# Residual add of images 1 to 13 moved from the accumulating DMA to the Vector engine

A Trainium2 kernel in raw Bass, reviewed for correctness before it was run.

## The reference

~~~python
import numpy as np
import jax
import jax.numpy as jnp
def _softmax(x, axis=-1):
    return jax.nn.softmax(x, axis=axis)
def _gelu(x):
    return jax.nn.gelu(x, approximate=True)
def _silu(x):
    return jax.nn.silu(x)
def _sigmoid(x):
    return jax.nn.sigmoid(x)
def _layernorm(x, axis=-1, eps=1e-05):
    m = jnp.mean(x, axis=axis, keepdims=True)
    v = jnp.var(x, axis=axis, keepdims=True)
    return (x - m) / jnp.sqrt(v + eps)
def _scatter_add(tgt, idx, src, axis=0):
    return tgt.at[idx].add(src)
def _segment_sum(src, seg, n):
    return jax.ops.segment_sum(src, seg, n)
kernel_name = 'mk_conv_preact_d2_conv_nchw256_r2_5adcac'
def setup_inputs(seed: int=0):
    np.random.seed(seed)
    _w = jnp.asarray
    def _rec_inputs():
        import jax
        import jax.numpy as jnp
        _gk = jax.random.key(seed)
        x = -0.0003929 + 0.9999 * jax.random.normal(jax.random.fold_in(_gk, 1), (16, 128, 32, 32), jnp.float32)
        return x
    x = _rec_inputs()
    def _L0_conv_setup():
        import jax, jax.numpy as jnp
        import numpy as np
        from jax import lax
        BN_EPS = 1e-05
        key = jax.random.key(seed)
        ks = jax.random.split(key, 4)
        B, C1, H, W = (16, 128, 32, 32)
        E, C2, K = (4, 128, 3)
        x = jax.random.normal(ks[0], (B, C1, H, W), dtype=jnp.float32)
        w_route = jax.random.normal(ks[1], (E, C1), dtype=jnp.float32) * 0.02
        b_route = jnp.zeros((E,), dtype=jnp.float32)
        w_experts = jax.random.normal(ks[2], (E, C2, C1, K, K), dtype=jnp.float32) * 0.02
        bn_gamma = jnp.ones((C2,), dtype=jnp.float32)
        bn_beta = jnp.zeros((C2,), dtype=jnp.float32)
        bn_mean = jnp.zeros((C2,), dtype=jnp.float32)
        bn_var = jnp.ones((C2,), dtype=jnp.float32)
        return {'x': x, 'w_route': w_route, 'b_route': b_route, 'w_experts': w_experts, 'bn_gamma': bn_gamma, 'bn_beta': bn_beta, 'bn_mean': bn_mean, 'bn_var': bn_var}
    _L0_conv_all = _L0_conv_setup()
    _L0_conv_in = {k: v for k, v in _L0_conv_all.items() if k in ('w_route', 'b_route', 'w_experts', 'bn_gamma', 'bn_beta', 'bn_mean', 'bn_var')}
    del _L0_conv_all
    def _L1_conv_setup():
        import jax, jax.numpy as jnp
        import numpy as np
        key = jax.random.key(seed)
        kx, kw = jax.random.split(key)
        x = jax.random.normal(kx, (32, 128, 56, 56), dtype=jnp.float32)
        W = jax.random.normal(kw, (128, 128, 3, 3), dtype=jnp.float32)
        return {'x': x, 'W': W}
    _L1_conv_all = _L1_conv_setup()
    _L1_conv_in = {k: v for k, v in _L1_conv_all.items() if k in ('W',)}
    del _L1_conv_all
    return {'x': x, 'L0_conv_w_route': _L0_conv_in['w_route'], 'L0_conv_b_route': _L0_conv_in['b_route'], 'L0_conv_w_experts': _L0_conv_in['w_experts'], 'L0_conv_bn_gamma': _L0_conv_in['bn_gamma'], 'L0_conv_bn_beta': _L0_conv_in['bn_beta'], 'L0_conv_bn_mean': _L0_conv_in['bn_mean'], 'L0_conv_bn_var': _L0_conv_in['bn_var'], 'L1_conv_W': _L1_conv_in['W']}
def reference(x, L0_conv_w_route, L0_conv_b_route, L0_conv_w_experts, L0_conv_bn_gamma, L0_conv_bn_beta, L0_conv_bn_mean, L0_conv_bn_var, L1_conv_W):
    import jax
    import jax.numpy as jnp
    def _L0_conv_ref(x, w_route, b_route, w_experts, bn_gamma, bn_beta, bn_mean, bn_var):
        import jax, jax.numpy as jnp
        import numpy as np
        from jax import lax
        BN_EPS = 1e-05
        pooled = jnp.mean(x, axis=(2, 3))
        routing = jax.nn.sigmoid(pooled @ w_route.T + b_route)
        E, Co, Ci, kh, kw = w_experts.shape
        w = w_experts.reshape(E * Co, Ci, kh, kw)
        pad = kh // 2
        y = lax.conv_general_dilated(x, w, window_strides=(1, 1), padding=[(pad, pad), (pad, pad)], dimension_numbers=('NCHW', 'OIHW', 'NCHW'))
        B, _, Ho, Wo = y.shape
        y = y.reshape(B, E, Co, Ho, Wo)
        out = jnp.einsum('beohw,be->bohw', y, routing)
        inv = bn_gamma / jnp.sqrt(bn_var + BN_EPS)
        out = out * inv[None, :, None, None] + (bn_beta - bn_mean * inv)[None, :, None, None]
        return jax.nn.silu(out)
    def _L1_conv_ref(x, W):
        import jax, jax.numpy as jnp
        import numpy as np
        Wb = jnp.sign(W)
        out = jax.lax.conv_general_dilated(x, Wb, window_strides=(1, 1), padding=((1, 1), (1, 1)), rhs_dilation=(1, 1), dimension_numbers=('NCHW', 'OIHW', 'NCHW'), feature_group_count=1)
        return out
    def _gn(v, G=32, eps=1e-05):
        B_, C_, H_, W_ = v.shape
        g = v.reshape(B_, G, C_ // G, H_, W_)
        m = jnp.mean(g, axis=(2, 3, 4), keepdims=True)
        s = jnp.var(g, axis=(2, 3, 4), keepdims=True)
        return ((g - m) / jnp.sqrt(s + eps)).reshape(v.shape)
    def _ln_c(v, eps=1e-06):
        m = jnp.mean(v, axis=1, keepdims=True)
        s = jnp.var(v, axis=1, keepdims=True)
        return (v - m) / jnp.sqrt(s + eps)
    def _ln_t(v, eps=1e-05):
        m = jnp.mean(v, axis=-1, keepdims=True)
        s = jnp.var(v, axis=-1, keepdims=True)
        return (v - m) / jnp.sqrt(s + eps)
    def _to_tokens(v):
        B_, C_, H_, W_ = v.shape
        return v.reshape(B_, C_, H_ * W_).transpose(0, 2, 1)
    def _from_tokens(t, like):
        B_, C_, H_, W_ = like.shape
        return t.transpose(0, 2, 1).reshape(B_, C_, H_, W_)
    x = x + _L0_conv_ref(_gn(x), L0_conv_w_route, L0_conv_b_route, L0_conv_w_experts, L0_conv_bn_gamma, L0_conv_bn_beta, L0_conv_bn_mean, L0_conv_bn_var)
    x = x + _L1_conv_ref(_gn(x), L1_conv_W)
    return x
_drawn_inputs = setup_inputs
def setup_inputs(seed=0):
    import zlib
    import numpy as np
    out = dict(_drawn_inputs(seed))
    spreads = {'L0_conv_b_route': (0.0, 0.381),
     'L0_conv_bn_gamma': (1.0, 0.2),
     'L0_conv_bn_beta': (0.0, 0.1),
     'L0_conv_bn_mean': (0.0, 0.1),
     'L0_conv_bn_var': (1.0, 0.2)}
    factors = {'L0_conv_w_route': 52.774}
    for name, (base, spread) in spreads.items():
        noise = np.random.default_rng([zlib.crc32(name.encode()), seed]).standard_normal(out[name].shape)
        drawn = base * np.exp(spread * noise) if base else spread * noise
        out[name] = jnp.asarray(drawn.astype(out[name].dtype))
    for name, factor in factors.items():
        out[name] = (out[name] * factor).astype(out[name].dtype)
    return out
~~~

## The kernel before

This version passed the check below.

Parts that the change does not touch are left out, as marked.

~~~python
from contextlib import ExitStack
import numpy as np
import concourse.bass as bass
from concourse import mybir
F32 = mybir.dt.float32
F16 = mybir.dt.float16
I32 = mybir.dt.int32
ALU = mybir.AluOpType
ACT = mybir.ActivationFunctionType
B, C, H, W = 16, 128, 32, 32
E, K = 4, 3
HW = H * W
GSIZE = 4
PH = H + 2
KCO = K * C
BANK = 512
GN_EPS = 1e-5
BN_EPS = 1e-5
ACT_SCALE = 256.0
ROOT_HW = 32.0
TILES, TROWS = H // 4, 4
POINTS = 6
M1, M2, P1, P2, P0, PINF = range(POINTS)
INVERSE_SCALE = -1.0 / 6.0
K_ZERO, K_INF = -1.5, -6.0
G0, G2, G1 = 0, 1, 2
KX_ORDER = (1, 0, 2)
TAP_ORDER = (4, 3, 5, 1, 0, 2, 7, 6, 8)
MID, IN = 0, 1
LAG = 3
CHAINS = B + LAG
LATE = 2
WARM = (9, 8)
P_GAMMA, P_BETA, P_MEAN, P_VAR, P_WROUTE, P_BROUTE, P_COLS = 0, 1, 2, 3, 4, 8, 12
def build(nc, x, w_experts, w_sign, params, out):
    x_v = x.rearrange("b c h w -> b c (h w)")
    out_v = out.rearrange("b c h w -> b c (h w)")
    we_v = w_experts.rearrange("p k e x o -> p k e (x o)")
    x_halves = x.rearrange("b c (s h) w -> b s c (h w)", s=2)
    ws_v = w_sign.rearrange("p y x o -> p (y x o)")
    with ExitStack() as ctx:
        def sb(name, shape, dt=F32):
            return ctx.enter_context(nc.sbuf_tensor(name, shape, dt))
        def psum(name, shape):
            return ctx.enter_context(nc.psum_tensor(name, shape, F32))
        def sem(name):
            return ctx.enter_context(nc.semaphore(name))
        X = sb("X", [C, B * HW])
        we = sb("we", [C, E, K, KCO])
        U = [sb(f"U{p}", [C, K, KCO]) for p in range(2)]
        UM = [sb(f"UM{p}", [C, 4, KCO]) for p in range(2)]
        even = sb("even", [C, 2, KCO])
        xn = [sb(f"xn{p}", [C, PH, W]) for p in range(2)]
        e_rows = sb("e_rows", [C, TILES, TROWS, W])
        f_rows = sb("f_rows", [C, TILES, 2, W])
        V = [sb(f"V{p}", [C, TILES, POINTS, W]) for p in range(2)]
        minus = sb("minus", [C, BANK])
        sums = sb("sums", [C, TILES, 2, W])
        diffs = sb("diffs", [C, TILES, 2, W])
        outer = sb("outer", [C, TILES, 2, W])
        y = [sb(f"y{p}", [C, TILES, TROWS, W]) for p in range(2)]
        hn = sb("hn", [C, HW])
        hi = [sb(f"hi{p}", [C, H, W], F16) for p in range(2)]
        lo = [sb(f"lo{p}", [C, H, W], F16) for p in range(2)]
        ev = [sb(f"ev{p}", [C, HW]) for p in range(2)]
        ws_raw = sb("ws_raw", [C, K * KCO])
        ws = sb("ws", [C, K * KCO], F16)
        prm = sb("prm", [C, P_COLS])
        ones = sb("ones", [C, C])
        gdist = sb("gdist", [C, C], I32)
        gge = sb("gge", [C, C])
        gmat = sb("gmat", [C, C])
        gmat_hw = sb("gmat_hw", [C, C])
        nhalf = sb("nhalf", [C, 2])
        bn_ve = sb("bn_ve", [C, 1])
        bn_rs = sb("bn_rs", [C, 1])
        bn_full = sb("bn_full", [C, 1])
        bn_mscale = sb("bn_mscale", [C, 1])
        bn_shift = sb("bn_shift", [C, 1])
        bn_direct = sb("bn_direct", [C, 1])
        bn_tiles = sb("bn_tiles", [C, 1])
        bshare = sb("bshare", [C, E])
        wroute = sb("wroute", [C, E])
        halves = sb("halves", [C, 2, 6])
        agg = {i: sb(f"agg{i}", [C, 2]) for i in (0, B - 1)}
        junk = {n: sb(f"junk_{n}", [C, HW]) for n in ("mean", "var", "mid")}
        warm_out = sb("warm_out", [C, 1])
        nm = sb("nm", [C, CHAINS, 2])
        var = sb("var", [C, CHAINS, 2])
        dev2 = sb("dev2", [C, CHAINS, 2])
        ve = sb("ve", [C, CHAINS, 2])
        rstd = sb("rstd", [C, CHAINS, 2])
        nbias = sb("nbias", [C, CHAINS, 2])
        ysum = sb("ysum", [C, B])
        zr = sb("zr", [C, B])
        pooled = sb("pooled", [C, B, E])
        th = sb("th", [C, B, E])
        route = sb("route", [C, B, E])
        pb = psum("pb", [C, TILES, 2, W])
        pa = psum("pa", [C, TILES, 2, W])
        pe_ = psum("pe_", [C, TILES, 2, W])
        pc = psum("pc", [C, 2, BANK])
        pd = psum("pd", [C, 2, BANK])
        ps = psum("ps", [C, BANK])
        gnm = ps[:, 0:2 * CHAINS].rearrange("p (c k) -> p c k", k=2)
        gvar = ps[:, 64:64 + 2 * CHAINS].rearrange("p (c k) -> p c k", k=2)
        logits = ps[:, 128:128 + E * B].rearrange("p (i e) -> p i e", e=E)
        x_half_loaded = sem("x_half_loaded")
        x_loaded = [sem(f"x_loaded{i}") for i in range(B)]
        we_loaded = [sem(f"we_loaded{g}") for g in range(K)]
        ws_loaded = sem("ws_loaded")
        prm_loaded = sem("prm_loaded")
        zeroed = sem("zeroed")
        gdist_ready = sem("gdist_ready")
        gge_ready = sem("gge_ready")
        gmat_ready = sem("gmat_ready")
        bn_ve_ready = sem("bn_ve_ready")
        bn_rs_ready = sem("bn_rs_ready")
        bn_ready = sem("bn_ready")
        route_prm_ready = sem("route_prm_ready")
        ws_ready = sem("ws_ready")
        halves_ready = sem("halves_ready")
        agg_ready = sem("agg_ready")
        nm_in_ready = sem("nm_in_ready")
        nm_mid_ready = sem("nm_mid_ready")
        var_in_ready = sem("var_in_ready")
        var_mid_ready = sem("var_mid_ready")
        gnm_ready = sem("gnm_ready")
        dev2_ready = sem("dev2_ready")
        gvar_ready = sem("gvar_ready")
        ve_ready = sem("ve_ready")
        rstd_ready = sem("rstd_ready")
        nbias_ready = sem("nbias_ready")
        zr_ready = sem("zr_ready")
        pooled_ready = sem("pooled_ready")
        logits_ready = sem("logits_ready")
        th_ready = sem("th_ready")
        route_ready = sem("route_ready")
        xn_ready = sem("xn_ready")
        mix_first = sem("mix_first")
        mixed = sem("mixed")
        even_ready = sem("even_ready")
        kernel_ready = sem("kernel_ready")
        e_ready = sem("e_ready")
        f_ready = sem("f_ready")
        v_ready = sem("v_ready")
        direct_ready = sem("direct_ready")
        m_ready = sem("m_ready")
        minus_ready = sem("minus_ready")
        sums_ready = sem("sums_ready")
        outer_ready = sem("outer_ready")
        y_ready = sem("y_ready")
        silu_ready = sem("silu_ready")
        added = [sem("added0"), sem("added1")]
        h_ready = sem("h_ready")
        hi_ready = sem("hi_ready")
        hn_ready = sem("hn_ready")
        lo_ready = sem("lo_ready")
        conv_ready = sem("conv_ready")
        evacuated = sem("evacuated")
        h_stored = [sem("h_stored0"), sem("h_stored1")]
        out_added = [sem("out_added0"), sem("out_added1")]
        out_ready = sem("out_ready")
        stored = sem("stored")
        ND = 1
        DVE_RESIDUAL = (0, B - 2, B - 1)
        def img(i):
            return X[:, i * HW:(i + 1) * HW]
        def flat(ap):
            return ap.rearrange("p a b -> p (a b)")
        def flat3(ap):
            return ap.rearrange("p t k w -> p (t k w)")
        def wait(eng, s, n):
            if n > 0:
                eng.wait_ge(s, n)
        def rank(t):
            return max(t - ND, 0)
        def mixes_before(t):
            return K * (E - 1) * min(t, ND) + (E - 1) * rank(t)
        def firsts_before(t):
            return K * min(t, ND) + rank(t)
        def direct_bank(i):
            return (pc, pd)[i + 2 - ND]
        def cols(c):
            return (IN if c < LAG else MID), (2 if c < B else 1)
        def dma_added_before(i):
            return sum(1 for j in range(i % 2, i, 2) if j not in DVE_RESIDUAL)
        def h_before(i):
            return sum(1 for j in DVE_RESIDUAL if j < i)
        def wait_h(eng, i):
            if i == B - 1:
                eng.wait_ge(h_ready, h_before(i) + 2)
            elif i in DVE_RESIDUAL:
                eng.wait_ge(h_ready, h_before(i) + 1)
            else:
                eng.wait_ge(added[i % 2], 16 * (dma_added_before(i) + 1))
        def silus(i):
            return i + 1 + (i == B - 1)
        def dev2s(c):
            return sum(cols(k)[1] - cols(k)[0] for k in range(c + 1))
        def out_parts(i):
            if i == B - 1:
                return ((BANK, BANK + BANK // 2), (0, BANK), (BANK + BANK // 2, HW))
            return ((0, BANK), (BANK, HW))
        def conv_psum(first, last):
            bank = first // BANK
            if last - first < BANK and last == HW:
                return flat3(pb[:])[:, 0:last - first]
            return pc[:, bank, first - bank * BANK:last - bank * BANK]
        def reach(k, first, last, size):
            return max(first, 1 - k), min(last, size + 1 - k)
        block = ctx.enter_context(nc.Block())
        @block.sync
        def _(sp):
            def load(i):
                sp.dma_start(img(i), x_v[i, :, :]).then_inc(x_loaded[i], 16)
            def load_row(slot, row):
                sp.dma_start(we[:, :, slot, :], we_v[:, row, :, :]).then_inc(we_loaded[slot], 16)
            sp.dma_start(img(0)[:, 0:BANK], x_halves[0, 0, :, :]).then_inc(x_half_loaded, 16)
            sp.dma_start(img(0)[:, BANK:HW], x_halves[0, 1, :, :]).then_inc(x_loaded[0], 16)
            sp.dma_start(prm[:], params).then_inc(prm_loaded, 16)
            load_row(G1, 1)
            load(1)
            load_row(G0, 0)
            load_row(G2, 2)
            load(2)
            load(3)
            sp.dma_start(ws_raw[:], ws_v).then_inc(ws_loaded, 16)
            for i in range(4, B):
                sp.wait_ge(x_loaded[i - 3], 16)
                load(i)
            for i in range(B - LATE):
                wait_h(sp, i)
                sp.dma_start(out_v[i, :, :], img(i)).then_inc(h_stored[i % 2], 16)
            done = 0
            for i in range(B - LATE, B):
                for first, last in out_parts(i):
                    done += 1
                    sp.wait_ge(out_ready, done)
                    sp.dma_start(out_v[i, :, first:last], img(i)[:, first:last]).then_inc(stored, 16)
            sp.wait_ge(stored, 16 * done)
            for p in range(2):
                sp.wait_ge(out_added[p], 16 * (B - LATE) // 2)
        @block.gpsimd
        def _(pool):
            g = nc.gpsimd
            def power(c):
                a, b = cols(c)
                pool.wait_ge(ve_ready, c + 1)
                g.tensor_tensor(rstd[:, c, a:b], ve[:, c, a:b], nhalf[:, a:b], ALU.pow).then_inc(rstd_ready, 1)
            def residual(i):
                pool.wait_ge(silu_ready, silus(i))
                g.dma_start(img(i), flat3(y[i % 2][:]), accum_op=ALU.add).then_inc(added[i % 2], 16)
            def add_output(i):
                pool.wait_ge(h_stored[i % 2], 16 * (i // 2 + 1))
                pool.wait_ge(evacuated, i + 1)
                g.dma_start(out_v[i, :, :], ev[i % 2][:], accum_op=ALU.add).then_inc(out_added[i % 2], 16)
            g.memset(nhalf[:], -0.5).then_inc(zeroed, 1)
            g.memset(ones[:], 1.0).then_inc(zeroed, 1)
            g.iota(gdist[:], [[GSIZE, C // GSIZE], [0, GSIZE]], base=0, channel_multiplier=-1) \
             .then_inc(gdist_ready, 1)
            for p in range(2):
                g.memset(xn[p][:, 0:PH:PH - 1, :], 0.0).then_inc(zeroed, 1)
            pool.wait_ge(zeroed, 1)
            pool.wait_ge(bn_ve_ready, 1)
            g.tensor_tensor(bn_rs[:], bn_ve[:], nhalf[:, 0:1], ALU.pow).then_inc(bn_rs_ready, 1)
            for c in range(LAG):
                power(c)
            for t in range(ND):
                if t not in DVE_RESIDUAL:
                    residual(t)
            for t in range(1, B + 1):
                power(t + LAG - 1)
                if 0 <= t - 2 < B - LATE:
                    add_output(t - 2)
                if ND <= t < B and t not in DVE_RESIDUAL:
                    residual(t)
        @block.tensor
        def _(pe):
            mm_ = nc.tensor.matmul
            def warm(products):
                for n in range(products):
                    mm_(pd[:, 0, 0:C], ones[:], ones[:], start=True, stop=True)
            def group_means(c):
                a, b = cols(c)
                if b > IN:
                    pe.wait_ge(nm_in_ready, c + 1)
                if a == MID:
                    pe.wait_ge(nm_mid_ready, c - LAG + 1)
                wait(pe, nbias_ready, c)
                wait(pe, zr_ready, min(c, B))
                wait(pe, th_ready, min(c, B))
                mm_(gnm[:, c, a:b], gmat[:], nm[:, c, a:b], start=True, stop=True).then_inc(gnm_ready, 1)
            def group_vars(c):
                a, b = cols(c)
                if b > IN:
                    pe.wait_ge(var_in_ready, c + 1)
                if a == MID:
                    pe.wait_ge(var_mid_ready, c - LAG + 1)
                pe.wait_ge(dev2_ready, dev2s(c))
                mm_(gvar[:, c, a:b], gmat[:], var[:, c, a:b], start=True, stop=False)
                mm_(gvar[:, c, a:b], gmat_hw[:], dev2[:, c, a:b], start=False, stop=True).then_inc(gvar_ready, 1)
            def route_logits(i):
                pe.wait_ge(pooled_ready, i + 1)
                mm_(logits[:, i, :], ones[:], pooled[:, i, :], start=True, stop=True).then_inc(logits_ready, 1)
            def direct_part(i, n, half):
                slot, ky = ((G1, 1), (G0, 0), (G2, 2))[n]
                pe.wait_ge(xn_ready, i + 1)
                pe.wait_ge(mixed, mixes_before(i) + (E - 1) * (n + 1))
                r0, r1 = reach(ky, half * (H // 2), (half + 1) * (H // 2), H)
                rows = direct_bank(i)[:, half, :].rearrange("p (h w) -> p h w", w=W)
                for kx in KX_ORDER:
                    c0, c1 = reach(kx, 0, W, W)
                    mm = mm_(rows[:, r0 - half * (H // 2):r1 - half * (H // 2), c0:c1],
                             U[i % 2][:, slot, kx * C:(kx + 1) * C],
                             xn[i % 2][:, r0 + ky:r1 + ky, c0 + kx - 1:c1 + kx - 1],
                             start=(n == 0 and kx == KX_ORDER[0]), stop=(n == K - 1 and kx == KX_ORDER[-1]))
                if n == K - 1:
                    mm.then_inc(direct_ready, 1)
            def point(t, bank, j, k, weights):
                for n, kx in enumerate(KX_ORDER):
                    c0, c1 = reach(kx, 0, W, W)
                    mm = mm_(bank[:, :, j, c0:c1], weights[:, kx * C:(kx + 1) * C],
                             V[t % 2][:, :, k, c0 + kx - 1:c1 + kx - 1], start=(n == 0), stop=(n == K - 1))
                return mm
            def minus_points(t):
                r = rank(t)
                pe.wait_ge(v_ready, 5 * r + 2)
                wait(pe, minus_ready, r)
                for j, k in enumerate((M1, M2)):
                    pe.wait_ge(kernel_ready, 4 * r + k + 1)
                    mm = point(t, pb, j, k, UM[t % 2][:, k, :])
                mm.then_inc(m_ready, 1)
            def plus_points(t):
                r = rank(t)
                pe.wait_ge(v_ready, 5 * r + 4)
                wait(pe, sums_ready, 2 * r)
                for j, k in enumerate((P1, P2)):
                    pe.wait_ge(kernel_ready, 4 * r + k + 1)
                    mm = point(t, pa, j, k, UM[t % 2][:, k, :])
                mm.then_inc(m_ready, 1)
            def end_points(t):
                r = rank(t)
                pe.wait_ge(v_ready, 5 * r + 5)
                wait(pe, y_ready, 4 * r)
                for j, (k, slot) in enumerate(((P0, G0), (PINF, G2))):
                    mm = point(t, pe_, j, k, U[t % 2][:, slot, :])
                mm.then_inc(m_ready, 1)
            def product(i, part, tap, first, last):
                ky, kx = tap // K, tap % K
                r0, r1 = reach(ky, first // W, last // W, H)
                c0, c1 = reach(kx, 0, W, W)
                rows = conv_psum(first, last).rearrange("p (h w) -> p h w", w=W)
                mm = mm_(rows[:, r0 - first // W:r1 - first // W, c0:c1], ws[:, tap * C:(tap + 1) * C],
                         (hi, lo)[part][i % 2][:, r0 + ky - 1:r1 + ky - 1, c0 + kx - 1:c1 + kx - 1],
                         start=(part == 0 and tap == TAP_ORDER[0]), stop=(part == 1 and tap == TAP_ORDER[-1]))
                if part == 1 and tap == TAP_ORDER[-1]:
                    mm.then_inc(conv_ready, 1)
            def sign_half(i, part, half):
                if half == 0:
                    pe.wait_ge((hi_ready, lo_ready)[part], i + 1)
                    if part == 0:
                        wait(pe, evacuated, min(i, B - LATE))
                for tap in TAP_ORDER:
                    product(i, part, tap, half * BANK, (half + 1) * BANK)
            def sign_conv_last():
# ... lines 367 to 585 left out
        def _(dve):
# ... lines 587 to 706 left out
            def inverse_inner(t):
# ... lines 708 to 718 left out
                if t >= 2:
                    if t - 2 in DVE_RESIDUAL:
                        dve.wait_ge(h_ready, h_before(t - 2) + 1)
                    else:
# ... lines 723 to 794 left out
            for t in range(1, B + 1):
# ... lines 796 to 824 left out
                transform_sums(t + 2)
                if t in DVE_RESIDUAL and ND <= t < B - 1:
                    residual(t)
                transform(t + 2)
# ... lines 829 to 837 left out
def kernel(x, L0_conv_w_route, L0_conv_b_route, L0_conv_w_experts, L0_conv_bn_gamma, L0_conv_bn_beta,
# ... lines 839 to 851 left out
    args = [nc.dram_tensor(n, a.shape, mybir.dt.from_np(a.dtype), kind="ExternalInput").ap() for n, a in arrays.items()]
    out = nc.dram_tensor("out", (B, C, H, W), F32, kind="ExternalOutput").ap()
# ... lines 854 to 857 left out
~~~

## The change

The change sets `DVE_RESIDUAL` to all sixteen images, so that `x + silu(conv)` is always formed by a Vector instruction on the resident copy in `X`. In its loop over `t` the GpSimd queue then keeps only the rstd powers and the accumulating output DMAs. The helpers `wait_h`, `h_before` and `dma_added_before` derive their counts from the tuple, so stores and consumers follow `h_ready` in place of `added`. The aim is to take the fixed latency of a DMA out of the path from SiLU to the second group norm.

~~~diff
--- before.py
+++ after.py
@@ -162,9 +162,9 @@
         out_added = [sem("out_added0"), sem("out_added1")]
         out_ready = sem("out_ready")
         stored = sem("stored")
         ND = 1
-        DVE_RESIDUAL = (0, B - 2, B - 1)
+        DVE_RESIDUAL = tuple(range(B))
         def img(i):
             return X[:, i * HW:(i + 1) * HW]
         def flat(ap):
             return ap.rearrange("p a b -> p (a b)")
~~~

## The check

The check is the build for the chip, then a run in the instruction-level simulator with its race detector on. The run must end, and the outputs must be finite and agree with the reference within bounds. The ways it can end:

A. it passes
B. a data race: two accesses to the same memory (SBUF, PSUM or DRAM) that nothing orders, a PSUM bank conflict among them
C. a semaphore race: a wait that different increments can meet, or an increment or clear that is not ordered with a wait and can change what the wait sees
D. deadlock or hang: instructions wait on each other for ever, whether the build finds the cycle, the simulator stops, or the run times out
E. NaN or inf turns up in an output or on the way
F. wrong values: finite, but they differ from the reference by more than the check allows
G. a read of memory that was never written or still holds another tile's data, or an access out of bounds
H. the build refuses the kernel: no space, an operand or instruction that the hardware rules do not allow, or a check of the builder such as low-precision accumulation
I. the chip stops the program with an error

## The review, before the run

**Counts of the new path.** `h_before(i)` becomes i. `wait_h` asks `h_ready >= i + 1` for images 0 to 14 and 17 for image 15. The Vector loop calls `residual(t)` for `ND <= t < B - 1`, which is 1 to 14. Images 0 and 15 were already Vector residuals and keep their own places. The increments come from one in-order engine, so the waits are unambiguous. `added` is never incremented, and no visible wait on it remains reachable. Safe as far as shown.

**Reuse of `y`.** `inverse_inner(t)` waits `h_ready >= h_before(t - 2) + 1`, which is t - 1. This covers the Vector read of `y[t % 2]` two images back. Safe.

**Deadlock.** At trip t the Vector engine now stops in `residual(t)` between `transform_sums(t + 2)` and `transform(t + 2)`. Image 14 used this place before, but with no transform left behind it. A cycle needs ScalarE to require Vector work queued behind `residual(t)`, such as part of `transform(t + 2)`, before SiLU of image t. The ScalarE body is not shown, so this stays open. On GpSimd, removing a wait cannot add a cycle.

**What the removed DMA also ordered.** `h_stored` has two semaphores for fourteen stores. SP issues `sp.dma_start(out_v[i, :, :], img(i)).then_inc(h_stored[i % 2], 16)` after `wait_h(sp, i)` and never waits for an earlier store. The reader is GpSimd, in `add_output(i)`: `pool.wait_ge(h_stored[i % 2], 16 * (i // 2 + 1))`.

In the old version GpSimd trip t=2 ran `power(4)`, then `add_output(0)`, then `residual(2)`. The accumulating DMA for image 2 was therefore issued only after the wait `h_stored[0] >= 16` had passed. SP's store 2 waited on that DMA through `added[0]`. So store 2 could not increment `h_stored[0]` before the wait for store 0 was met. The same held for every i and i + 2. The exceptions in the old tuple were harmless: image 0 is first of its parity, and images 14 and 15 store through `stored`.

Now store 2 waits only for `h_ready >= 3`, which comes from the Vector engine. Can another path carry GpSimd's wait to h(2)?
- After `add_output(0)`, the next GpSimd compute release is `power(5)`. Chain 5 has image 2 as its MID column (5 - LAG), so it comes after h(2).
- `out_added[0]` protects `ev[0]`, which is next filled by the evacuation of image 2, again after h(2).
- `power(4)` precedes `add_output(0)`, so it carries nothing about the wait.
- `X` holds all images, so nothing visible has to wait for a store in order to reuse `img(0)`.

No ordering is left. Stores 0 and 2 can both be in flight on `h_stored[0]`, and the wait for 16 can be met by a mixture of their increments. The Trainium skill's DMA page says that two DMAs in flight on one semaphore let a wait pass early, and that DMAs on one queue do not complete in order. Real spacing between stores is probably long enough for right values, but a detector that follows ordering need not see an early arrival. The accumulation into `out_v[0]` then also lacks a proven order after store 0.

**Other semaphores.** Final waits on `out_added[p]` for 16·7 and on `stored` for the full count need every increment, so they are unambiguous. Each `x_loaded[i]` belongs to one image.

**Numerics, shapes, space.** The add is fp32 on either path. No tile, bank or index changes, and `h_ready` peaks at 17. Safe.

**Least trust:** `h_stored[i % 2]`, whose two-deep reuse depended on GpSimd issuing `residual(i)` after `add_output(i - 2)`.

A 19, B 8, C 58, D 11, E 1, F 1, G 1, H 1, I 0.

Forecast: C.

## The result

The version failed with a semaphore race.

~~~text
SemaphoreRace: SP (I-91) increments semaphore 171:h_stored0 from 16 to 32 and is not ordered after Pool (I-148)'s wait for it >= 16, which can be met by SP (I-87) (incremented it to 16) and also by this update: on hardware the wait may pass after either.
~~~

## The repair

A later version passed the same check. Against the failing version:

~~~diff
--- before.py
+++ after.py
@@ -152,19 +152,19 @@
         y_ready = sem("y_ready")
         silu_ready = sem("silu_ready")
         added = [sem("added0"), sem("added1")]
         h_ready = sem("h_ready")
         hi_ready = sem("hi_ready")
         hn_ready = sem("hn_ready")
         lo_ready = sem("lo_ready")
         conv_ready = sem("conv_ready")
         evacuated = sem("evacuated")
-        h_stored = [sem("h_stored0"), sem("h_stored1")]
+        h_stored = [sem(f"h_stored{i}") for i in range(B - LATE)]
         out_added = [sem("out_added0"), sem("out_added1")]
         out_ready = sem("out_ready")
         stored = sem("stored")
         ND = 1
         DVE_RESIDUAL = tuple(range(B))
         def img(i):
             return X[:, i * HW:(i + 1) * HW]
         def flat(ap):
             return ap.rearrange("p a b -> p (a b)")
@@ -225,19 +225,19 @@
             load_row(G2, 2)
             load(2)
             load(3)
             sp.dma_start(ws_raw[:], ws_v).then_inc(ws_loaded, 16)
             for i in range(4, B):
                 sp.wait_ge(x_loaded[i - 3], 16)
                 load(i)
             for i in range(B - LATE):
                 wait_h(sp, i)
-                sp.dma_start(out_v[i, :, :], img(i)).then_inc(h_stored[i % 2], 16)
+                sp.dma_start(out_v[i, :, :], img(i)).then_inc(h_stored[i], 16)
             done = 0
             for i in range(B - LATE, B):
                 for first, last in out_parts(i):
                     done += 1
                     sp.wait_ge(out_ready, done)
                     sp.dma_start(out_v[i, :, first:last], img(i)[:, first:last]).then_inc(stored, 16)
             sp.wait_ge(stored, 16 * done)
             for p in range(2):
                 sp.wait_ge(out_added[p], 16 * (B - LATE) // 2)
@@ -246,19 +246,19 @@
             g = nc.gpsimd
             def power(c):
                 a, b = cols(c)
                 pool.wait_ge(ve_ready, c + 1)
                 g.tensor_tensor(rstd[:, c, a:b], ve[:, c, a:b], nhalf[:, a:b], ALU.pow).then_inc(rstd_ready, 1)
             def residual(i):
                 pool.wait_ge(silu_ready, silus(i))
                 g.dma_start(img(i), flat3(y[i % 2][:]), accum_op=ALU.add).then_inc(added[i % 2], 16)
             def add_output(i):
-                pool.wait_ge(h_stored[i % 2], 16 * (i // 2 + 1))
+                pool.wait_ge(h_stored[i], 16)
                 pool.wait_ge(evacuated, i + 1)
                 g.dma_start(out_v[i, :, :], ev[i % 2][:], accum_op=ALU.add).then_inc(out_added[i % 2], 16)
             g.memset(nhalf[:], -0.5).then_inc(zeroed, 1)
             g.memset(ones[:], 1.0).then_inc(zeroed, 1)
             g.iota(gdist[:], [[GSIZE, C // GSIZE], [0, GSIZE]], base=0, channel_multiplier=-1) \
              .then_inc(gdist_ready, 1)
             for p in range(2):
                 g.memset(xn[p][:, 0:PH:PH - 1, :], 0.0).then_inc(zeroed, 1)
             pool.wait_ge(zeroed, 1)
~~~

## Which parts matter

Each of these was run through the same check:

- only the part of the repair at lines 161 to 161 (from `h_stored = [sem("h_stored0"), sem("h_stored1")]`) of the failing version: failed with a semaphore race, as before
- only the part of the repair at lines 234 to 234 (from `sp.dma_start(out_v[i, :, :], img(i)).then_inc(h_stored[i % 2], 16)`) of the failing version: was refused by the build ("IndexError: list index out of range /   line 854, in kernel: build(nc, *args, out) /   line 213, in build: @block.sync")
- only the part of the repair at lines 255 to 255 (from `pool.wait_ge(h_stored[i % 2], 16 * (i // 2 + 1))`) of the failing version: was refused by the build ("IndexError: list index out of range /   line 854, in kernel: build(nc, *args, out) /   line 244, in build: @block.gpsimd")
- the repair without its part at lines 161 to 161 (from `h_stored = [sem("h_stored0"), sem("h_stored1")]`) of the failing version: was refused by the build ("IndexError: list index out of range /   line 854, in kernel: build(nc, *args, out) /   line 213, in build: @block.sync")
- the repair without its part at lines 234 to 234 (from `sp.dma_start(out_v[i, :, :], img(i)).then_inc(h_stored[i % 2], 16)`) of the failing version: failed with a semaphore race, as before
- the repair without its part at lines 255 to 255 (from `pool.wait_ge(h_stored[i % 2], 16 * (i // 2 + 1))`) of the failing version: deadlocked ("DeadlockException: Deadlock detected! / simulate(): machine quiescent with 14 timeline(s) still parked — deadlock: /   core 0 I-158: parked on SemWait { wait: SyncWait { sync_type: semaphore, id: 171, ant_name: Some("h_stored0"), wait_mode: sem_ge_imm, wait_value: Some(32), wait_reg: None }, receive_overhead_ns: 8 }")

## Why

The changed line is `DVE_RESIDUAL = tuple(range(B))`. The fault lies in semaphores whose safe reuse had depended on the old value of that tuple.

Fourteen stores share two semaphores. SP issues `sp.dma_start(out_v[i, :, :], img(i)).then_inc(h_stored[i % 2], 16)` with no direct wait in that loop for an earlier store to land. GpSimd reads the count in `add_output(i)` through `pool.wait_ge(h_stored[i % 2], 16 * (i // 2 + 1))`. On a chip such a count is sound only if store i + 2 cannot increment before store i has landed in full.

In the passing version a loop through GpSimd gave that order:
- In trip t=2 GpSimd issued `power(4)`, `add_output(0)` and then `residual(2)`.
- The DMA in `residual(2)` incremented `added[0]`.
- SP's `wait_h(sp, 2)` waited for `added[0]` at 16, because `dma_added_before(2)` is 0 with image 0 in the tuple.

So store 2 could start only after the wait in `add_output(0)` had passed. The same loop covered every later pair up to store 13. Images 14 and 15 do not use `h_stored`.

With all images in the tuple, GpSimd issues no `residual`. `wait_h(sp, 2)` becomes `h_ready >= 3`, which the Vector engine supplies. Nothing then orders store 2 after GpSimd's wait.

The message fits this count. Only image 0 gives a wait of 16 on `h_stored0`. Store 0 is the update to 16 (I-87), store 2 is the update from 16 to 32 (I-91), and I-148 is the wait in `add_output(0)`. By the same arithmetic later pairs on both semaphores are open too, but the message names only this pair.

The repair gives each store its own semaphore: fourteen in the list, an increment of `h_stored[i]`, and a wait for 16 on it. A second increment no longer exists, so only store i can meet the wait of `add_output(i)`. This is a cure, because the accumulation into `out_v[i]` is now ordered after the plain store of the same bytes. `DVE_RESIDUAL` keeps all sixteen images, so the move to the Vector engine is not itself at fault.

All three parts are needed, as the runs show:
- The longer list alone still raced, since both users still indexed by `i % 2`.
- Either use alone indexed past a list of two, and the build refused it. The repair without the longer list failed in the same way.
- Without the change at the increment, even stores still met on one semaphore, and the race remained.
- Without the change at the wait, the run deadlocked. GpSimd waited for `h_stored0` at 32, which by the code is `add_output(2)`, while store 0 alone incremented that semaphore and left it at 16.

Making SP wait on `out_added` before store i + 2 might also restore the order with two semaphores. This was not run.

The evidence does not settle whether the failing version would have produced correct numbers in the simulator, since the check stopped at the race.

## On a chip

Harm is possible: the Trainium skill's page "DMA: Bandwidth & Descriptors" reports that two DMAs in flight on one semaphore can meet a wait early, and that a plain write landing between an accumulating DMA's read and its write is lost. By the code, `add_output(0)` could then accumulate into `out_v[0]` while part of store 0 is still on its way, leaving wrong output. No run above shows whether the stores ever come close enough in time for this.

## The review in hindsight

The review was right on both the letter and the place. The deciding step was to ask "What the removed DMA also ordered" instead of only recounting `h_ready`. It followed trip t=2 of GpSimd and found that `residual(2)` had carried the passed wait of `add_output(0)` on to SP's store 2. It then tried other paths in the printed code, `power(5)`, `out_added[0]`, `power(4)` and reuse of `X`, and found none that holds.

There are two small flaws. The wait by which `out_added[0]` "protects `ev[0]`" is in no printed line, so its place after h(2) was assumed; the result bears out that no such wait ordered store 2. The remark that the spacing between stores "is probably long enough for right values" has no number behind it.

The deadlock that it left open over `residual(t)` before `transform(t + 2)` did not occur. The repaired version keeps the full tuple and passed.

## What to carry to other kernels

When a change moves work from one engine or queue to another, list what the removed instruction ordered besides its own data: every wait its engine had passed before issuing it was carried to whoever waited on it. For each counting semaphore with several DMAs in turn, find the path from the wait for count n, or from the full landing of the DMAs that it counts, to the issue of the DMA that adds the next increment, and check that it survives the change. If there is none, give each transfer in flight its own semaphore, and change the declaration, the increment and the wait together. Here every partial version raced, failed to build or deadlocked.
